# Output stores regrouped from four batches to eight per DMA, with a new output layout, a reworked first-round SP schedule and new `stored` counts

A Trainium2 kernel in raw Bass, reviewed for correctness before it was run.

## The reference

~~~python
import numpy as np
import jax
import jax.numpy as jnp
def _softmax(x, axis=-1):
    return jax.nn.softmax(x, axis=axis)
def _gelu(x):
    return jax.nn.gelu(x, approximate=True)
def _silu(x):
    return jax.nn.silu(x)
def _sigmoid(x):
    return jax.nn.sigmoid(x)
def _layernorm(x, axis=-1, eps=1e-05):
    m = jnp.mean(x, axis=axis, keepdims=True)
    v = jnp.var(x, axis=axis, keepdims=True)
    return (x - m) / jnp.sqrt(v + eps)
def _scatter_add(tgt, idx, src, axis=0):
    return tgt.at[idx].add(src)
def _segment_sum(src, seg, n):
    return jax.ops.segment_sum(src, seg, n)
kernel_name = 'mk_cond_resid_d2_seqx_r2_c5e634'
def setup_inputs(seed: int=0):
    np.random.seed(seed)
    _w = jnp.asarray
    def _rec_inputs():
        import jax
        import jax.numpy as jnp
        _rk = jax.random.key(seed)
        x = -7.109e-05 + 0.9999 * jax.random.normal(jax.random.fold_in(_rk, 1), (128, 128, 1024), jnp.float32)
        _lenS = 128 - jax.random.randint(jax.random.fold_in(_rk, 7), (128,), 0, max(1, 128 // 4) + 1, jnp.int32)
        _lenS2 = 128 - jax.random.randint(jax.random.fold_in(_rk, 8), (128,), 0, max(1, 128 // 4) + 1, jnp.int32)
        itok_B_1_198 = jax.random.randint(jax.random.fold_in(_rk, 11), (128,), 1, 199, jnp.int32)
        itok_B_0_7 = jax.random.randint(jax.random.fold_in(_rk, 12), (128,), 0, 8, jnp.int32)
        fside_8xS_0 = -0.00162727 + 0.0609077 * jax.random.normal(jax.random.fold_in(_rk, 13), (8, 128), jnp.float32)
        return (x, itok_B_1_198, itok_B_0_7, fside_8xS_0)
    x, itok_B_1_198, itok_B_0_7, fside_8xS_0 = _rec_inputs()
    def _L0_cond_setup():
        import jax, jax.numpy as jnp
        import numpy as np
        B, C, T = (128, 128, 1024)
        S, D = (200, 128)
        key = jax.random.key(seed)
        k1, k2, k3 = jax.random.split(key, 3)
        x = jax.random.normal(k1, (B, C, T), dtype=jnp.float32)
        conditions = jax.random.randint(k2, (B,), 0, S, dtype=jnp.int64)
        weights = jax.random.normal(k3, (S, C, D), dtype=jnp.float32) / jnp.sqrt(jnp.float32(C))
        return {'x': x, 'conditions': conditions, 'weights': weights}
    _L0_cond_all = _L0_cond_setup()
    _L0_cond_in = {k: v for k, v in _L0_cond_all.items() if k in ('weights',)}
    del _L0_cond_all
    def _L1_cond_setup():
        import jax, jax.numpy as jnp
        import numpy as np
        B, C, T = (64, 128, 1024)
        D, N = (128, 8)
        key = jax.random.key(seed)
        k_x, k_s, k_w, k_b = jax.random.split(key, 4)
        scale = 1.0 / np.sqrt(C)
        x = jax.random.normal(k_x, (B, C, T), dtype=jnp.float32)
        subjects = jax.random.randint(k_s, (B,), 0, N, dtype=jnp.int64)
        weights = jax.random.normal(k_w, (N, C, D), dtype=jnp.float32) * scale
        bias = jax.random.normal(k_b, (N, D), dtype=jnp.float32) * scale
        return {'x': x, 'subjects': subjects, 'weights': weights, 'bias': bias}
    _L1_cond_all = _L1_cond_setup()
    _L1_cond_in = {k: v for k, v in _L1_cond_all.items() if k in ('weights',)}
    del _L1_cond_all
    return {'x': x, 'itok_B_1_198': itok_B_1_198, 'itok_B_0_7': itok_B_0_7, 'fside_8xS_0': fside_8xS_0, 'L0_cond_weights': _L0_cond_in['weights'], 'L1_cond_weights': _L1_cond_in['weights']}
def reference(x, itok_B_1_198, itok_B_0_7, fside_8xS_0, L0_cond_weights, L1_cond_weights):
    import jax
    import jax.numpy as jnp
    def _L0_cond_ref(x, conditions, weights):
        import jax, jax.numpy as jnp
        import numpy as np
        B, C, T = (128, 128, 1024)
        S, D = (200, 128)
        w = weights[conditions]
        return jnp.einsum('bct,bcd->bdt', x, w)
    def _L1_cond_ref(x, subjects, weights, bias):
        import jax, jax.numpy as jnp
        import numpy as np
        B, C, T = (64, 128, 1024)
        D, N = (128, 8)
        w = weights[subjects]
        b = bias[subjects]
        out = jnp.einsum('bct,bcd->bdt', x, w)
        out = out + b[:, :, None]
        return out
    x = x + _L0_cond_ref(x, itok_B_1_198, L0_cond_weights)
    x = x + _L1_cond_ref(x, itok_B_0_7, L1_cond_weights, fside_8xS_0)
    return x
_drawn_inputs = setup_inputs
def setup_inputs(seed=0):
    import zlib
    import numpy as np
    out = dict(_drawn_inputs(seed))
    spreads = {}
    factors = {}
    for name, (base, spread) in spreads.items():
        noise = np.random.default_rng([zlib.crc32(name.encode()), seed]).standard_normal(out[name].shape)
        drawn = base * np.exp(spread * noise) if base else spread * noise
        out[name] = jnp.asarray(drawn.astype(out[name].dtype))
    for name, factor in factors.items():
        out[name] = (out[name] * factor).astype(out[name].dtype)
    return out
~~~

## The kernel before

This version passed the check below.

~~~python
from contextlib import ExitStack
import concourse.bass as bass
from concourse import mybir
F32 = mybir.dt.float32
I32 = mybir.dt.int32
ALU = mybir.AluOpType
ACT = mybir.ActivationFunctionType
def conditioned_residual_kernel(nc, x, cond, w0_t, w1_bias, out):
    NQ, C, QB, T = x.shape
    B = NQ * QB
    N0, _, D = w0_t.shape
    N1 = w1_bias.shape[1]
    assert C == D == 128
    PAIR = 2
    QUAD = QB // PAIR
    QUADS = 6
    RING = QUADS * QUAD
    PAIRS = B // PAIR
    ROUNDS = PAIRS // RING
    LAST = RING - 1
    ROUND_B = RING * PAIR
    HALF = T // 2
    MB = 2
    YB = 2
    PB = 4
    TAIL = PAIRS - ROUNDS * RING
    END = TAIL - 1
    assert TAIL == 2 * QUAD and HALF <= 512
    assert RING % MB == 0 and RING % PB == 0 and ROUND_B % YB == 0
    with ExitStack() as ctx:
        def sb(name, shape, dt=F32):
            return ctx.enter_context(nc.sbuf_tensor(name, shape, dt))
        def sem(name):
            return ctx.enter_context(nc.semaphore(name))
        xy = sb("xy", [C, RING, PAIR, T])
        w0_home = sb("w0_home", [C, B, D])
        w0_pick = sb("w0_pick", [C, PB, PAIR, D])
        j_all = sb("j_all", [C, N1, D + 1])
        j_pick = sb("j_pick", [C, PB, PAIR, D + 1])
        m_sb = sb("m_sb", [C, PB, PAIR, D])
        eye = sb("eye", [C, D])
        load_words = sb("load_words", [1, B, 2], I32)
        cond_words = sb("cond_words", [1, 2, B], I32)
        pick_words = sb("pick_words", [1, B, 2], I32)
        cond0_row = sb("cond0_row", [1, B])
        cond0_col = sb("cond0_col", [B, 1])
        ones = sb("ones", [1, B])
        batch_less_b = sb("batch_less_b", [B, B])
        same = sb("same", [B, B])
        same_batch = sb("same_batch", [B, B])
        home_less_b = sb("home_less_b", [B, 1])
        y_ps = ctx.enter_context(nc.psum_tensor("y_ps", [D, YB, 2, HALF], F32))
        m_ps = ctx.enter_context(nc.psum_tensor("m_ps", [C, MB, 512], F32))
        home_ps = ctx.enter_context(nc.psum_tensor("home_ps", [1, 512], F32))
        cond0_ps = ctx.enter_context(nc.psum_tensor("cond0_ps", [B, 512], F32))
        cond_loaded = sem("cond_loaded")
        ones_ready = sem("ones_ready")
        cond0_row_ready = sem("cond0_row_ready")
        cond0_spread = sem("cond0_spread")
        batch_counted = sem("batch_counted")
        home_step = sem("home_step")
        home_turned = sem("home_turned")
        home_ready = sem("home_ready")
        w1_loaded = sem("w1_loaded")
        pair_loaded = [sem(f"pair_loaded{s}") for s in range(QUAD)]
        x_loaded = [sem(f"x_loaded{q}") for q in range(QUADS)]
        w0_loaded = [sem(f"w0_loaded{s}") for s in range(RING)]
        stored = [sem(f"stored{q}") for q in range(QUADS)]
        last_pair_loaded = sem("last_pair_loaded")
        last_x_loaded = [sem(f"last_x_loaded{n}") for n in range(2 * PAIR)]
        last_stored = sem("last_stored")
        eye_cleared = sem("eye_cleared")
        eye_ready = sem("eye_ready")
        j_ready = sem("j_ready")
        picked = sem("picked")
        product_ready = sem("product_ready")
        m_ready = [sem(f"m_ready{s}") for s in range(MB)]
        y_ready = sem("y_ready")
        left_out = [sem(f"left_out{s}") for s in range(YB)]
        right_out = [sem(f"right_out{s}") for s in range(YB)]
        def half(h):
            return slice(h * HALF, (h + 1) * HALF)
        def slots(s, pairs):
            return xy[:, s:s + pairs, :, :].rearrange("c s k t -> c (s k t)")
        def quad_of(t, r, q):
            return t[bass.ds(r * QUADS + q, 1), :, :, :].rearrange("n c k t -> (n c) (k t)")
        def pair_of(t, n, s):
            return t[n, :, (s % QUAD) * PAIR:(s % QUAD + 1) * PAIR, :].rearrange("c k t -> c (k t)")
        def stored_once(r, q):
            return r * 16 + (16 if q == 0 else 0)
        def last_out(k, h):
            return out[NQ - 1, :, QB - PAIR + k, half(h)]
        block = ctx.enter_context(nc.Block())
        @block.sync
        def _(sp):
            def words_of(words):
                return nc.values_load_multi_w_load_instructions(
                    words, engines=(mybir.EngineType.SP,), min_val=0, max_val=N0 - 1,
                    skip_runtime_bounds_check_because="the reference indexes a table of N0 rows with each cond word, "
                                                      "and each word of need is 0 or 1")[1]
            def load_one(b, s, i, needed):
                sp.dma_start(w0_home[:, bass.ds(b, 1), :].rearrange("k b c -> k (b c)"),
                             w0_t[bass.ds(i, 1), :, :].rearrange("n k c -> (n k) c"),
                             cond=needed).then_inc(w0_loaded[s], 16)
            def load_w0_first(q):
                words = words_of(cond_words[0:1, 0, q * QB:(q + 1) * QB])
                for k in range(QB):
                    load_one(q * QB + k, q * QUAD + k // PAIR, words[k], None)
            def load_w0(r, s, pairs=1):
                for n in range(s, s + pairs):
                    sp.wait_ge(w0_loaded[n], r * (PAIR * 16))
                b = r * ROUND_B + s * PAIR
                words = words_of(load_words[0:1, bass.ds(b, pairs * PAIR), :].rearrange("o b f -> o (b f)"))
                for k in range(pairs * PAIR):
                    load_one(b + k, s + k // PAIR, words[2 * k], words[2 * k + 1])
            def load_quad(r, q):
                sp.dma_start(slots(q * QUAD, QUAD), quad_of(x, r, q)).then_inc(x_loaded[q], 16)
            def load_pair(n, s, loaded):
                sp.dma_start(slots(s, 1), pair_of(x, n, s)).then_inc(loaded, 16)
            def wait_out(r, s):
                for k in range(PAIR):
                    b = s * PAIR + k
                    sp.wait_ge(left_out[b % YB], r * (ROUND_B // YB) + (b // YB + 1))
                    sp.wait_ge(right_out[b % YB], r * (ROUND_B // YB) + (b // YB + 1))
            def store_quad(r, q):
                wait_out(r, q * QUAD + QUAD - 1)
                sp.dma_start(quad_of(out, r, q), slots(q * QUAD, QUAD)).then_inc(stored[q], 16)
            def store_pair(r, s):
                wait_out(r, s)
                sp.dma_start(pair_of(out, r * QUADS + s // QUAD, s), slots(s, 1)).then_inc(stored[s // QUAD], 16)
            def step(r, q):
                load_w0_of(r, q)
                store_quad(*((r - 1, q + 1) if q + 1 < QUADS else (r, 0)))
                sp.wait_ge(stored[q], stored_once(r, q))
                load_quad(r, q)
            def load_w0_of(r, q):
                load_w0(r, q * QUAD, QUAD)
            sp.dma_start(j_all[:].rearrange("c n d -> c (n d)"), w1_bias.rearrange("c n d -> c (n d)"))\
              .then_inc(w1_loaded, 16)
            for s in range(QUAD):
                load_pair(0, s, pair_loaded[s])
            sp.wait_ge(cond_loaded, 16)
            for q in range(QUADS):
                load_w0_first(q)
                if q + 1 < QUADS:
                    load_quad(0, q + 1)
            sp.wait_ge(home_ready, 4)
            for s in range(QUAD):
                store_pair(0, s)
            with sp.Fori(1, ROUNDS) as r:
                for q in range(QUADS):
                    step(r, q)
            step(ROUNDS, 0)
            load_w0_of(ROUNDS, 1)
            store_quad(ROUNDS - 1, 2)
            sp.wait_ge(stored[1], stored_once(ROUNDS, 1))
            load_pair(NQ - 1, END - 1, last_pair_loaded)
            for k in range(PAIR):
                for h in range(2):
                    sp.dma_start(xy[:, END, k, half(h)], x[NQ - 1, :, QB - PAIR + k, half(h)])\
                      .then_inc(last_x_loaded[2 * k + h], 16)
            for q in range(3, QUADS):
                store_quad(ROUNDS - 1, q)
            store_quad(ROUNDS, 0)
            store_pair(ROUNDS, END - 1)
            for k in range(PAIR):
                b = END * PAIR + k
                sp.wait_ge(left_out[b % YB], ROUNDS * (ROUND_B // YB) + b // YB + 1)
                sp.dma_start(last_out(k, 0), xy[:, END, k, half(0)]).then_inc(last_stored, 16)
            sp.wait_ge(last_stored, 2 * PAIR * 16)
        @block.gpsimd
        def _(pool):
            def wait_free(r, s):
                n, behind = (r, s - PB) if s >= PB else (r - 1, s - PB + RING)
                for k in range(PAIR):
                    b = behind * PAIR + k
                    pool.wait_ge(left_out[b % YB], n * (ROUND_B // YB) + (b // YB + 1))
                    pool.wait_ge(right_out[b % YB], n * (ROUND_B // YB) + (b // YB + 1))
            def pick(r, s):
                wait_free(r, s)
                pool.wait_ge(w0_loaded[s], r * (PAIR * 16) + PAIR * 16)
                _, words = nc.values_load_multi_w_load_instructions(
                    pick_words[0:1, bass.ds(r * ROUND_B + s * PAIR, PAIR), :].rearrange("o b f -> o (b f)"),
                    engines=(mybir.EngineType.Pool,),
                    skip_runtime_bounds_check_because="each word is checked against its own range below")
                for k in range(PAIR):
                    home = nc.s_assert_within(words[2 * k], 0, B - 1)
                    i = nc.s_assert_within(words[2 * k + 1], 0, N1 - 1)
                    nc.gpsimd.tensor_copy(w0_pick[:, s % PB, k, :],
                                          w0_home[:, bass.ds(home, 1), :].rearrange("k b c -> k (b c)"))
                    last = nc.gpsimd.tensor_copy(
                        j_pick[:, s % PB, k, :], j_all[:, bass.ds(i, 1), :].rearrange("c n d -> c (n d)"))
                last.then_inc(picked, 1)
            def pick_first(s):
                _, words = nc.values_load_multi_w_load_instructions(
                    cond_words[0:1, 1, s * PAIR:(s + 1) * PAIR], engines=(mybir.EngineType.Pool,),
                    skip_runtime_bounds_check_because="each word is checked against its own range below")
                if s >= PB:
                    wait_free(0, s)
                for k in range(PAIR):
                    i = nc.s_assert_within(words[k], 0, N1 - 1)
                    last = nc.gpsimd.tensor_copy(
                        j_pick[:, s % PB, k, :], j_all[:, bass.ds(i, 1), :].rearrange("c n d -> c (n d)"))
                last.then_inc(picked, 1)
            nc.gpsimd.memset(ones[:], 1.0).then_inc(ones_ready, 1)
            nc.gpsimd.memset(eye[:], 0.0).then_inc(eye_cleared, 1)
            pool.wait_ge(eye_cleared, 1)
            nc.gpsimd.affine_select(out=eye[:], in_=eye[:], compare_op=ALU.not_equal, fill=1.0, base=0,
                                    pattern=[[-1, D]], channel_multiplier=1).then_inc(eye_ready, 1)
            nc.gpsimd.iota(batch_less_b[:], pattern=[[1, B]], base=-B, channel_multiplier=0,
                           allow_small_or_imprecise_dtypes=True).then_inc(batch_counted, 1)
            pool.wait_ge(cond_loaded, 16)
            pool.wait_ge(j_ready, 1)
            for s in range(RING):
                pick_first(s)
            pool.wait_ge(home_ready, 4)
            with pool.Fori(1, ROUNDS) as r:
                for s in range(RING):
                    pick(r, s)
            for s in range(TAIL):
                pick(ROUNDS, s)
        @block.tensor
        def _(pe):
            def product(r, s, first=False):
                pe.wait_ge(picked, r * RING + (s + 1))
                if first:
                    pe.wait_ge(w0_loaded[s], PAIR * 16)
                if not first or s >= MB:
                    pe.wait_ge(m_ready[s % MB], r * (RING // MB) + s // MB)
                for k in range(PAIR):
                    w0_of_k = w0_home[:, s * PAIR + k, :] if first else w0_pick[:, s % PB, k, :]
                    last = nc.tensor.matmul(m_ps[:, s % MB, k * D:(k + 1) * D], w0_of_k,
                                            j_pick[:, s % PB, k, 0:D], start=True, stop=True)
                last.then_inc(product_ready, 1)
            def results(r, s, k, first=False, last=False):
                b = s * PAIR + k
                if k == 0:
                    if last and s >= QUAD:
                        if s < END:
                            pe.wait_ge(last_pair_loaded, 16)
                    elif first and s < QUAD:
                        pe.wait_ge(pair_loaded[s], 16)
                    else:
                        pe.wait_ge(x_loaded[s // QUAD], r * 16 + (16 if s >= QUAD else 0))
                    pe.wait_ge(m_ready[s % MB], r * (RING // MB) + (s // MB + 1))
                for h in range(2):
                    if last and s == END:
                        pe.wait_ge(last_x_loaded[2 * k + h], 16)
                    if not first or b >= YB:
                        pe.wait_ge((left_out, right_out)[h][b % YB], r * (ROUND_B // YB) + b // YB)
                    nc.tensor.matmul(y_ps[:, b % YB, h, :], m_sb[:, s % PB, k, :], xy[:, s, k, half(h)],
                                     start=True, stop=True).then_inc(y_ready, 1)
            pe.wait_ge(ones_ready, 1)
            pe.wait_ge(cond0_row_ready, 1)
            nc.tensor.matmul(cond0_ps[:, 0:B], ones[:], cond0_row[:], start=True, stop=True)
            nc.tensor.matmul(cond0_ps[:, B:B + 1], cond0_row[:], ones[0:1, 0:1], start=True, stop=True)\
              .then_inc(cond0_spread, 1)
            product(0, 0, first=True)
            pe.wait_ge(eye_ready, 1)
            pe.wait_ge(home_step, 4)
            nc.tensor.matmul(home_ps[0:1, 0:B], home_less_b[:], eye[:], start=True, stop=True)\
              .then_inc(home_turned, 1)
            for s in range(1, RING):
                results(0, s - 1, 0, first=True)
                product(0, s, first=True)
                results(0, s - 1, 1, first=True)
            with pe.Fori(1, ROUNDS) as r:
                results(r - 1, LAST, 0)
                product(r, 0)
                results(r - 1, LAST, 1)
                for s in range(1, RING):
                    results(r, s - 1, 0)
                    product(r, s)
                    results(r, s - 1, 1)
            results(ROUNDS - 1, LAST, 0)
            product(ROUNDS, 0)
            results(ROUNDS - 1, LAST, 1)
            for s in range(1, TAIL):
                results(ROUNDS, s - 1, 0, last=True)
                product(ROUNDS, s)
                results(ROUNDS, s - 1, 1, last=True)
            for k in range(PAIR):
                results(ROUNDS, END, k, last=True)
        @block.vector
        def _(dve):
            dve.wait_ge(cond_loaded, 16)
            nc.vector.tensor_copy(cond0_row[:], cond_words[:, 0, :]).then_inc(cond0_row_ready, 1)
            dve.wait_ge(w1_loaded, 16)
            dve.wait_ge(eye_ready, 1)
            nc.vector.tensor_tensor(j_all[:, :, 0:D], j_all[:, :, 0:D],
                                    eye[:].rearrange("c (o d) -> c o d", o=1).to_broadcast([C, N1, D]), ALU.add)\
              .then_inc(j_ready, 1)
            dve.wait_ge(cond0_spread, 1)
            nc.vector.tensor_copy(cond0_col[:], cond0_ps[:, B:B + 1]).then_inc(home_step, 1)
            dve.wait_ge(home_step, 1)
            nc.vector.tensor_scalar(same[:], cond0_ps[:, 0:B], cond0_col[:], None, ALU.is_equal).then_inc(home_step, 1)
            dve.wait_ge(home_step, 2)
            dve.wait_ge(batch_counted, 1)
            nc.vector.tensor_tensor(same_batch[:], same[:], batch_less_b[:], ALU.mult).then_inc(home_step, 1)
            dve.wait_ge(home_step, 3)
            nc.vector.tensor_reduce(home_less_b[:], same_batch[:], mybir.AxisListType.X, ALU.min)\
              .then_inc(home_step, 1)
            nc.vector.tensor_copy(load_words[:, :, 0], cond_words[:, 0, :]).then_inc(home_ready, 1)
            nc.vector.tensor_copy(pick_words[:, :, 1], cond_words[:, 1, :]).then_inc(home_ready, 1)
            dve.wait_ge(home_turned, 1)
            nc.vector.tensor_tensor(load_words[:, :, 1], home_ps[0:1, 0:B], batch_less_b[0:1, :], ALU.is_equal)\
              .then_inc(home_ready, 1)
            nc.vector.tensor_scalar(pick_words[:, :, 0], home_ps[0:1, 0:B], float(B), None, ALU.add)\
              .then_inc(home_ready, 1)
            def sum_m(r, s):
                dve.wait_ge(picked, r * RING + (s + 1))
                dve.wait_ge(product_ready, r * RING + (s + 1))
                nc.vector.tensor_tensor(m_sb[:, s % PB, :, :],
                                        m_ps[:, s % MB, 0:PAIR * D].rearrange("c (k d) -> c k d", k=PAIR),
                                        j_pick[:, s % PB, :, 0:D], ALU.add).then_inc(m_ready[s % MB], 1)
            def left(r, s, k):
                b = s * PAIR + k
                dve.wait_ge(y_ready, r * (2 * ROUND_B) + (2 * b + 1))
                nc.vector.tensor_scalar(xy[:, s, k, half(0)], y_ps[:, b % YB, 0, :], j_pick[:, s % PB, k, D:D + 1], None,
                                        ALU.add).then_inc(left_out[b % YB], 1)
            sum_m(0, 0)
            with dve.Fori(0, ROUNDS) as r:
                for s in range(RING):
                    left(r, s, 0)
                    sum_m(*((r, s + 1) if s < LAST else (r + 1, 0)))
                    left(r, s, 1)
            for s in range(TAIL):
                left(ROUNDS, s, 0)
                if s < END:
                    sum_m(ROUNDS, s + 1)
                left(ROUNDS, s, 1)
        @block.scalar
        def _(act):
            def right(r, s, k):
                b = s * PAIR + k
                if k == 0:
                    act.wait_ge(picked, r * RING + (s + 1))
                act.wait_ge(y_ready, r * (2 * ROUND_B) + (2 * b + 2))
                nc.scalar.activation(xy[:, s, k, half(1)], y_ps[:, b % YB, 1, :], ACT.Identity,
                                     bias=j_pick[:, s % PB, k, D:D + 1]).then_inc(right_out[b % YB], 1)
            act.dma_start(cond_words[:].rearrange("o f b -> o (f b)"), cond).then_inc(cond_loaded, 16)
            with act.Fori(0, ROUNDS) as r:
                for s in range(RING):
                    for k in range(PAIR):
                        right(r, s, k)
            for s in range(END):
                for k in range(PAIR):
                    right(ROUNDS, s, k)
            for k in range(PAIR):
                b = END * PAIR + k
                right(ROUNDS, END, k)
                act.wait_ge(right_out[b % YB], ROUNDS * (ROUND_B // YB) + b // YB + 1)
                act.dma_start(last_out(k, 1), xy[:, END, k, half(1)]).then_inc(last_stored, 16)
            for q in range(QUADS):
                act.wait_ge(stored[q], stored_once(ROUNDS, q) + (16 if q < 2 else 0))
def kernel(x, itok_B_1_198, itok_B_0_7, fside_8xS_0, L0_cond_weights, L1_cond_weights):
    import numpy as np
    import concourse.bacc as bacc
    from concourse.bass_utils import run_bass_kernel_spmd
    nc = bacc.Bacc("TRN2", target_bir_lowering=False, num_devices=1)
    x = np.asarray(x)
    B, C, T = x.shape
    QB = 4
    x_quads = np.ascontiguousarray(x.reshape(B // QB, QB, C, T).transpose(0, 2, 1, 3))
    arrays = {
        "x": x_quads,
        "cond": np.concatenate([np.asarray(itok_B_1_198), np.asarray(itok_B_0_7)]).reshape(1, -1),
        "w0_t": np.ascontiguousarray(np.asarray(L0_cond_weights).transpose(0, 2, 1)),
        "w1_bias": np.concatenate([np.asarray(L1_cond_weights).transpose(1, 0, 2),
                                   np.asarray(fside_8xS_0).T[:, :, None]], axis=2),
    }
    aps = [nc.dram_tensor(name, a.shape, mybir.dt.from_np(a.dtype), kind="ExternalInput").ap()
           for name, a in arrays.items()]
    out = nc.dram_tensor("out", (B // QB, C, QB, T), mybir.dt.from_np(x.dtype), kind="ExternalOutput").ap()
    conditioned_residual_kernel(nc, *aps, out)
    result = run_bass_kernel_spmd(nc, [arrays], core_ids=[0])
    return np.ascontiguousarray(result.results[0]["out"].transpose(0, 2, 1, 3)).reshape(B, C, T)
~~~

## The change

The change halves the number of steady-state output stores by writing eight batches (four pairs) per DMA into an output laid out as `(B // EB, C, EB, T)`. Inputs still arrive in quads of four batches. Round 0 is stored pair by pair and the first eight of round 1 in two halves, so that stores start early and the ring refills smoothly. One `stored` semaphore per eight replaces one per quad, and `stored_once` gives the count that a refill of the ring must wait for.

~~~diff
--- before.py
+++ after.py
@@ -6,16 +6,19 @@
 ALU = mybir.AluOpType
 ACT = mybir.ActivationFunctionType
 def conditioned_residual_kernel(nc, x, cond, w0_t, w1_bias, out):
     NQ, C, QB, T = x.shape
+    NE, _, EB, _ = out.shape
     B = NQ * QB
     N0, _, D = w0_t.shape
     N1 = w1_bias.shape[1]
     assert C == D == 128
     PAIR = 2
     QUAD = QB // PAIR
-    QUADS = 6
-    RING = QUADS * QUAD
+    EIGHT = EB // PAIR
+    EIGHTS = 3
+    RING = EIGHTS * EIGHT
+    QUADS = RING // QUAD
     PAIRS = B // PAIR
     ROUNDS = PAIRS // RING
     LAST = RING - 1
     ROUND_B = RING * PAIR
@@ -24,9 +27,9 @@
     YB = 2
     PB = 4
     TAIL = PAIRS - ROUNDS * RING
     END = TAIL - 1
-    assert TAIL == 2 * QUAD and HALF <= 512
+    assert TAIL == EIGHT == 2 * QUAD and HALF <= 512
     assert RING % MB == 0 and RING % PB == 0 and ROUND_B % YB == 0
     with ExitStack() as ctx:
         def sb(name, shape, dt=F32):
             return ctx.enter_context(nc.sbuf_tensor(name, shape, dt))
@@ -64,9 +67,9 @@
         w1_loaded = sem("w1_loaded")
         pair_loaded = [sem(f"pair_loaded{s}") for s in range(QUAD)]
         x_loaded = [sem(f"x_loaded{q}") for q in range(QUADS)]
         w0_loaded = [sem(f"w0_loaded{s}") for s in range(RING)]
-        stored = [sem(f"stored{q}") for q in range(QUADS)]
+        stored = [sem(f"stored{e}") for e in range(EIGHTS)]
         last_pair_loaded = sem("last_pair_loaded")
         last_x_loaded = [sem(f"last_x_loaded{n}") for n in range(2 * PAIR)]
         last_stored = sem("last_stored")
         eye_cleared = sem("eye_cleared")
@@ -85,12 +88,16 @@
         def quad_of(t, r, q):
             return t[bass.ds(r * QUADS + q, 1), :, :, :].rearrange("n c k t -> (n c) (k t)")
         def pair_of(t, n, s):
             return t[n, :, (s % QUAD) * PAIR:(s % QUAD + 1) * PAIR, :].rearrange("c k t -> c (k t)")
-        def stored_once(r, q):
-            return r * 16 + (16 if q == 0 else 0)
+        def eight_of(t, r, e):
+            return t[bass.ds(r * EIGHTS + e, 1), :, :, :].rearrange("n c k t -> (n c) (k t)")
+        def part_of(t, n, s, pairs):
+            return t[n, :, s * PAIR:(s + pairs) * PAIR, :].rearrange("c k t -> c (k t)")
+        def stored_once(r, e):
+            return r * 16 + EIGHT * 16 - 16 + (16 if e == 0 else 0)
         def last_out(k, h):
-            return out[NQ - 1, :, QB - PAIR + k, half(h)]
+            return out[NE - 1, :, EB - PAIR + k, half(h)]
         block = ctx.enter_context(nc.Block())
         @block.sync
         def _(sp):
             def words_of(words):
@@ -121,19 +128,22 @@
                 for k in range(PAIR):
                     b = s * PAIR + k
                     sp.wait_ge(left_out[b % YB], r * (ROUND_B // YB) + (b // YB + 1))
                     sp.wait_ge(right_out[b % YB], r * (ROUND_B // YB) + (b // YB + 1))
-            def store_quad(r, q):
-                wait_out(r, q * QUAD + QUAD - 1)
-                sp.dma_start(quad_of(out, r, q), slots(q * QUAD, QUAD)).then_inc(stored[q], 16)
-            def store_pair(r, s):
-                wait_out(r, s)
-                sp.dma_start(pair_of(out, r * QUADS + s // QUAD, s), slots(s, 1)).then_inc(stored[s // QUAD], 16)
-            def step(r, q):
-                load_w0_of(r, q)
-                store_quad(*((r - 1, q + 1) if q + 1 < QUADS else (r, 0)))
-                sp.wait_ge(stored[q], stored_once(r, q))
-                load_quad(r, q)
+            def store_eight(r, e):
+                wait_out(r, e * EIGHT + EIGHT - 1)
+                sp.dma_start(eight_of(out, r, e), slots(e * EIGHT, EIGHT)).then_inc(stored[e], 16)
+            def store_part(r, s, pairs):
+                wait_out(r, s + pairs - 1)
+                e = s // EIGHT
+                sp.dma_start(part_of(out, r * EIGHTS + e, s % EIGHT, pairs), slots(s, pairs)).then_inc(stored[e], 16)
+            def step(r, e):
+                load_w0_of(r, 2 * e)
+                store_eight(*((r - 1, e + 1) if e + 1 < EIGHTS else (r, 0)))
+                load_w0_of(r, 2 * e + 1)
+                sp.wait_ge(stored[e], stored_once(r - 1, e))
+                load_quad(r, 2 * e)
+                load_quad(r, 2 * e + 1)
             def load_w0_of(r, q):
                 load_w0(r, q * QUAD, QUAD)
             sp.dma_start(j_all[:].rearrange("c n d -> c (n d)"), w1_bias.rearrange("c n d -> c (n d)"))\
               .then_inc(w1_loaded, 16)
@@ -144,26 +154,49 @@
                 load_w0_first(q)
                 if q + 1 < QUADS:
                     load_quad(0, q + 1)
             sp.wait_ge(home_ready, 4)
-            for s in range(QUAD):
-                store_pair(0, s)
-            with sp.Fori(1, ROUNDS) as r:
-                for q in range(QUADS):
-                    step(r, q)
-            step(ROUNDS, 0)
+            load_w0_of(1, 0)
+            for s in range(EIGHT + QUAD):
+                store_part(0, s, 1)
+            sp.wait_ge(stored[0], EIGHT * 16)
+            load_quad(1, 0)
+            load_w0_of(1, 1)
+            for s in range(EIGHT + QUAD, 2 * EIGHT):
+                store_part(0, s, 1)
+            load_quad(1, 1)
+            load_w0_of(1, 2)
+            for s in range(2 * EIGHT, 2 * EIGHT + QUAD):
+                store_part(0, s, 1)
+            sp.wait_ge(stored[1], EIGHT * 16)
+            load_quad(1, 2)
+            load_w0_of(1, 3)
+            for s in range(2 * EIGHT + QUAD, RING):
+                store_part(0, s, 1)
+            load_quad(1, 3)
+            load_w0_of(1, 4)
+            store_part(1, 0, QUAD)
+            sp.wait_ge(stored[2], EIGHT * 16)
+            load_quad(1, 4)
+            load_w0_of(1, 5)
+            store_part(1, QUAD, QUAD)
+            load_quad(1, 5)
+            with sp.Fori(2, ROUNDS) as r:
+                for e in range(EIGHTS):
+                    step(r, e)
+            load_w0_of(ROUNDS, 0)
+            store_eight(ROUNDS - 1, 1)
             load_w0_of(ROUNDS, 1)
-            store_quad(ROUNDS - 1, 2)
-            sp.wait_ge(stored[1], stored_once(ROUNDS, 1))
+            sp.wait_ge(stored[0], stored_once(ROUNDS - 1, 0))
+            load_quad(ROUNDS, 0)
             load_pair(NQ - 1, END - 1, last_pair_loaded)
             for k in range(PAIR):
                 for h in range(2):
                     sp.dma_start(xy[:, END, k, half(h)], x[NQ - 1, :, QB - PAIR + k, half(h)])\
                       .then_inc(last_x_loaded[2 * k + h], 16)
-            for q in range(3, QUADS):
-                store_quad(ROUNDS - 1, q)
-            store_quad(ROUNDS, 0)
-            store_pair(ROUNDS, END - 1)
+            store_eight(ROUNDS - 1, 2)
+            store_part(ROUNDS, 0, QUAD)
+            store_part(ROUNDS, END - 1, 1)
             for k in range(PAIR):
                 b = END * PAIR + k
                 sp.wait_ge(left_out[b % YB], ROUNDS * (ROUND_B // YB) + b // YB + 1)
                 sp.dma_start(last_out(k, 0), xy[:, END, k, half(0)]).then_inc(last_stored, 16)
@@ -350,18 +383,18 @@
                 b = END * PAIR + k
                 right(ROUNDS, END, k)
                 act.wait_ge(right_out[b % YB], ROUNDS * (ROUND_B // YB) + b // YB + 1)
                 act.dma_start(last_out(k, 1), xy[:, END, k, half(1)]).then_inc(last_stored, 16)
-            for q in range(QUADS):
-                act.wait_ge(stored[q], stored_once(ROUNDS, q) + (16 if q < 2 else 0))
+            for e in range(EIGHTS):
+                act.wait_ge(stored[e], stored_once(ROUNDS - 1, e) + (32 if e == 0 else 0))
 def kernel(x, itok_B_1_198, itok_B_0_7, fside_8xS_0, L0_cond_weights, L1_cond_weights):
     import numpy as np
     import concourse.bacc as bacc
     from concourse.bass_utils import run_bass_kernel_spmd
     nc = bacc.Bacc("TRN2", target_bir_lowering=False, num_devices=1)
     x = np.asarray(x)
     B, C, T = x.shape
-    QB = 4
+    EB, QB = 8, 4
     x_quads = np.ascontiguousarray(x.reshape(B // QB, QB, C, T).transpose(0, 2, 1, 3))
     arrays = {
         "x": x_quads,
         "cond": np.concatenate([np.asarray(itok_B_1_198), np.asarray(itok_B_0_7)]).reshape(1, -1),
@@ -370,8 +403,8 @@
                                    np.asarray(fside_8xS_0).T[:, :, None]], axis=2),
     }
     aps = [nc.dram_tensor(name, a.shape, mybir.dt.from_np(a.dtype), kind="ExternalInput").ap()
            for name, a in arrays.items()]
-    out = nc.dram_tensor("out", (B // QB, C, QB, T), mybir.dt.from_np(x.dtype), kind="ExternalOutput").ap()
+    out = nc.dram_tensor("out", (B // EB, C, EB, T), mybir.dt.from_np(x.dtype), kind="ExternalOutput").ap()
     conditioned_residual_kernel(nc, *aps, out)
     result = run_bass_kernel_spmd(nc, [arrays], core_ids=[0])
     return np.ascontiguousarray(result.results[0]["out"].transpose(0, 2, 1, 3)).reshape(B, C, T)
~~~

## The check

The check is the build for the chip, then a run in the instruction-level simulator with its race detector on. The run must end, and the outputs must be finite and agree with the reference within bounds. The ways it can end:

A. it passes
B. a data race: two accesses to the same memory (SBUF, PSUM or DRAM) that nothing orders, a PSUM bank conflict among them
C. a semaphore race: a wait that different increments can meet, or an increment or clear that is not ordered with a wait and can change what the wait sees
D. deadlock or hang: instructions wait on each other for ever, whether the build finds the cycle, the simulator stops, or the run times out
E. NaN or inf turns up in an output or on the way
F. wrong values: finite, but they differ from the reference by more than the check allows
G. a read of memory that was never written or still holds another tile's data, or an access out of bounds
H. the build refuses the kernel: no space, an operand or instruction that the hardware rules do not allow, or a check of the builder such as low-precision accumulation
I. the chip stops the program with an error

## The review, before the run

Constants: RING=12, EIGHT=4, QUAD=2, EIGHTS=3, QUADS=6, ROUNDS=5, TAIL=4, END=3. The asserts hold.

**Counts on `stored[e]` (highest risk).** This is the semaphore that SP waits on between a store's read of `xy` and the next `load_quad` that overwrites those slots.
- Round 0 issues one `store_part(0, s, 1)` per pair, so each `stored[e]` gains 4×16 = 64. The prologue waits use `EIGHT * 16` = 64, which is right.
- Round 1 stores eight 0 in two parts: `store_part(1, 0, QUAD)` and `store_part(1, QUAD, QUAD)`. That brings `stored[0]` to 96.
- Every later eight before the tail adds 16. After round r, for r from 1 to 4, the totals are 64+16r for e=1,2 and 80+16r for e=0.

`stored_once` returns `r * 16 + EIGHT * 16 - 16 + (16 if e == 0 else 0)`, which is 48+16r, or 64+16r for e=0. The callers already pass `r - 1`, so the `- 16` takes off one store too many.

| Place | Waits for | Needs |
|---|---|---|
| `step(2, 0)`, `stored[0]` | 80 | 96 |
| `step(2, 1)`, `stored[1]` | 64 | 80 |
| `step(2, 2)`, `stored[2]` | 64 | 80 |
| tail, `stored[0]` | 128 | 144 |
| Activation end, e=0 | 160 | 176 |
| Activation end, e=1,2 | 112 | 128 |

**First consequence, `step(2, 0)`.** The last value SP observed on `stored[0]` is 64. The two half-eight stores of round 1 are then outstanding, and nothing waits for the first before the second is issued. `sp.wait_ge(stored[e], stored_once(r - 1, e))` asks for 80, which either store's +16 can meet. On hardware, a mixture of both stores' per-engine increments can meet it too. The Trainium skill's "DMA: Bandwidth & Descriptors" page describes this for two DMAs in flight on one semaphore, and says that a shared queue does not order them.

The old code avoided such partial waits. `load_w0` waits for the earlier `w0_loaded` count although its destinations are all distinct. Individually awaited loads have their own semaphores (`pair_loaded`, `last_x_loaded`).

**Second consequence.** `load_quad(2, 0)` and `load_quad(2, 1)` write slots 0–3, which those two stores read. In `step(2, 1)` the wait for 64 was already met in the prologue. That wait therefore does not hold `load_quad(2, 2)` behind `store_eight(1, 1)`, which reads the slots that it overwrites. The wait comes before the loads, so the ambiguous wait should be reported first. Actual values would probably survive, because the store has about four pairs of compute in which to finish.

**Checked and safe.**
- Prologue refills: slots 0–3 follow `stored[0]` ≥ 64, slots 4–7 follow `stored[1]` ≥ 64, and slots 8–11 follow `stored[2]` ≥ 64.
- `x_loaded[q]`: one load per round, and none for quad 0 in round 0. This matches PE's `r * 16 + (16 if s >= QUAD else 0)`.
- `w0_loaded`: every quad is loaded exactly once per round. `load_w0_of(1, 0)` comes after `home_ready` ≥ 4.
- Deadlock: each store that ends at pair s needs `product` of pair s+1, whose weights are always issued earlier. For example, `store_part(1, 0, QUAD)` needs quad 1 of round 1, issued before it. Low wait values cannot hang.
- `wait_out` on the last pair covers both parities of `left_out` and `right_out`, which each increment in engine order.
- Layout: `eight_of` uses index `r * EIGHTS + e`. `part_of` with `s % EIGHT` covers pairs 0–2 of eight 15, and `last_out` covers the last two batches. The host transpose is generic.
- Shapes: an eight is 8192 fp32 per partition on both sides. SBUF and PSUM allocations are unchanged, and so are the numerics.

The least trusted place is `stored_once` with its use in `step`, first at r=2, e=0.

Chances: A 3%, B 37%, C 55%, D 1%, E 0.5%, F 1.5%, G 1%, H 0.5%, I 0.5%.

Forecast: C

## The result

The version failed with a semaphore race.

~~~text
SemaphoreRace: SP (I-4381) waits for semaphore $129 stored0 >= 80, which can be met by SP (I-681) (incremented it to 80) and also by SP (I-763) (incremented it to 96): on hardware the wait may pass after either.
~~~

## The repair

A later version passed the same check. Against the failing version:

~~~diff
--- before.py
+++ after.py
@@ -94,7 +94,7 @@
         def part_of(t, n, s, pairs):
             return t[n, :, s * PAIR:(s + pairs) * PAIR, :].rearrange("c k t -> c (k t)")
         def stored_once(r, e):
-            return r * 16 + EIGHT * 16 - 16 + (16 if e == 0 else 0)
+            return EIGHT * 16 + r * 16 + (16 if e == 0 else 0)
         def last_out(k, h):
             return out[NE - 1, :, EB - PAIR + k, half(h)]
         block = ctx.enter_context(nc.Block())
~~~

## Why

**The fault.** The fault is the formula `return r * 16 + EIGHT * 16 - 16 + (16 if e == 0 else 0)` together with its callers. They pass the round before the refill: `stored_once(r - 1, e)` in `step`, `stored_once(ROUNDS - 1, 0)` in the SP tail and `stored_once(ROUNDS - 1, e)` on Activation. The `- 16` and the `r - 1` take off the same store twice. With the refilling round as the argument, the old formula would have given the right number.

**Count on `stored[0]`, in SP's code order:**
- The four `store_part(0, s, 1)` calls for s = 0 to 3 bring it to 64. SP waits for exactly that, in `sp.wait_ge(stored[0], EIGHT * 16)`.
- `store_part(1, 0, QUAD)` brings it to 80.
- `store_part(1, QUAD, QUAD)` brings it to 96.
- Trip r=2 of `sp.Fori(2, ROUNDS)`, e=0, waits for `stored_once(1, 0)` = 16 + 64 - 16 + 16 = 80.

The two half-eight stores are issued without any wait on `stored[0]` between them. `wait_out` looks only at `left_out` and `right_out`. When SP reaches the wait for 80, two stores of 16 are outstanding above the last observed value, 64. Either one can supply the sixteen that are missing.

The message says the same: the wait `>= 80` can be met by I-681, which took the count to 80, and by I-763, which took it to 96. From the count above, these are the two stores of round 1's first eight. The only `stored[0]` wait that evaluates to 80 is the one at r=2, e=0. The r=3 trip asks for 96.

**The repair.** The only changed line is `return EIGHT * 16 + r * 16 + (16 if e == 0 else 0)`. With r=1, e=0 it gives 96, which is every increment issued on `stored[0]` by then. The wait can be met only when both stores are complete.

The other uses are corrected too. `step(2, 1)` and `step(2, 2)` go from 64 to 80, and the tail goes from 128 to 144. Activation's final waits go from 160 to 176 for e=0 and from 112 to 128 for e=1,2. Each now equals the full count of stores issued before that point, or by the end for Activation.

This is a cure and does not merely quiet the checker. The guarded event is `load_quad` rewriting `xy` slots that a store reads. In the failing version `step(2, 1)` asked for 64, already observed in the prologue, so that wait did not hold `load_quad(2, 2)` behind `store_eight(1, 1)`. After the repair that wait requires this very store.

The repair left the layout, the prologue, the `w0` loads and the tail's order as they were.

**Not settled.** The tool shows one message. No run shows whether the detector would also have reported the `xy` overlap, or whether the failing version's output values were wrong.

## On a chip

Harm is not shown: the wait for 80 may pass while one of the two stores is still reading `xy`, and no wait holds later refills behind the store of their own slots. The Trainium skill's "DMA: Bandwidth & Descriptors" page supports the early pass, since two DMAs in flight on one semaphore can fill a count together before either has fully landed. The same page also says that, within one queue of one DMA engine, an earlier descriptor has finished reading by the time a later one completes. The stores and the refills are both on SP's queue, so whether or how often an overwrite would occur is not known, and the page does not accept a shared queue in place of the semaphore wait. By the code, each refill in `step` comes after results about one eight later, which gives the stores time to finish; no chip run is shown.

## The review in hindsight

The forecast was right, and so was the cause. The deciding step was the table of actual totals on `stored[e]` against the evaluated `stored_once`, and the remark that "The callers already pass `r - 1`, so the `- 16` takes off one store too many." It also placed the wait for 80 in `step(2, 0)` with both half-eight stores outstanding, which is what the tool reported.

Separating C from B rested on code order: the ambiguous wait precedes the `load_quad` that it guards. That fits the message.

One gap is real. The table lists Activation's final waits as 160 against 176 and 112 against 128, but the review never says what follows. The kernel's closing waits on `stored` could pass before the last store of each eight had been confirmed.

## What to carry to other kernels

When stores are regrouped so that some rounds add more increments than others, tabulate the running total on each semaphore and evaluate every wait with its real arguments. Look especially for an offset that appears both in the helper and in the caller. If a wait asks for more than the last observed value but less than the total issued so far, and two DMAs that nothing orders are outstanding above that value, either of which can supply the count that is missing, its meaning is ambiguous. A count that is one DMA short may also leave the buffer reuse it guards unordered, so check the refill behind it as well.
